# Token embedding, state-space scan mixer, normalisation and expert MLP with GELU

A Trainium2 kernel in raw Bass, and a series of changes to it. Each change is traced through the code, then its result is given.

The kernel takes eight batches of 512 tokens through an embedding gather, a scan over `X`, a mixer, an attention-like map and a two-layer expert MLP. Each engine runs its own program; rounds `j` from -3 upward stagger the batches, so one round handles `xh` for batch `j + 3`, the residual `h` for batch `j + 2`, `xa` and `xaT_p` for batch `j + 1`, and the first MLP layer for batch `j`. The tensor engine writes eight PSUM banks that are reused across stages, the scalar engine copies or applies GELU out of them, and the vector engine forms low-order parts, sums and reciprocals. Counting semaphores order every hand-over of a bank or buffer between engines.

## The inputs

The reference program's inputs, by name, type and shape:

~~~text
x: int32 [8, 512]
L0_tok_emb_weight: float32 [125, 128]
L0_tok_conv_weight: float32 [128, 1, 2]
L0_attn_init_states: float32 [4, 64]
L0_attn_A: float32 [64, 64]
L0_attn_B: float32 [128, 256]
L0_attn_C: float32 [256, 128]
L0_attn_D: float32 [128, 128]
L0_ffn_ln_g: float32 [128]
L0_ffn_ln_b: float32 [128]
L0_ffn_attn_w: float32 [128, 128]
L0_ffn_attn_b: float32 [128]
L0_ffn_gate_w: float32 [8, 128]
L0_ffn_fc1_w: float32 [8, 512, 128]
L0_ffn_fc1_b: float32 [8, 512]
L0_ffn_fc2_w: float32 [8, 128, 512]
L0_ffn_fc2_b: float32 [8, 128]
L0_ffn_next_w: float32 [128, 128]
L0_ffn_next_b: float32 [128]
~~~

## The kernel

This version passes the check below. Parts that the changes do not touch are left out, as marked.

~~~python
from contextlib import ExitStack
import concourse.bass as bass
import numpy as np
from concourse import mybir
ALU = mybir.AluOpType
ACT = mybir.ActivationFunctionType
AX = mybir.AxisListType
F32 = mybir.dt.float32
BF16 = mybir.dt.bfloat16
F32R = mybir.dt.float32r
I32 = mybir.dt.int32
P = 128
NB = 8
L = 512
T = 16
NCH = L // T
NG = 2
GB = NB // NG
VOC = 125
NH, DH = 4, 64
NP = NH * DH // P
CH = 128
NE, HID = 8, 512
HC = HID // P
TQ = P // NCH
NQ = T // TQ
EXT = T + 1
HALF = L // 2
QMAX = 127.0
EPS = 1e-5
ROUND = 12582912.0
E2 = float(np.exp(np.float32(2.0)))
NS = 2
LEVELS = NCH.bit_length() - 1
POWERS = (1, 2, 3, 4, 8, 12, 16)
HID_SLOTS = 4
RUN = 4
RUNS = T // RUN
DVE_ROUND = NB - 2
HT_SLOTS = 4
LAG = 4
PA_COLS = dict(a=P, at=P, b=NP * P, bt=NP * P, init=NP, ln_g=1, ln_b=1, attn_b=1, next_b=1,
               fc1_b=NE * HC, fc2_b=NE)
PC_COLS = dict(ident=P, iota=1, swap=P)
PB_COLS = dict(nw=CH, c=NP * CH, d=CH, attn=CH)
def spans(cols):
    out, at = {}, 0
    for name, n in cols.items():
        out[name] = slice(at, at + n)
        at += n
    return out, at
PA, PA_N = spans(PA_COLS)
PB, PB_N = spans(PB_COLS)
PC, PC_N = spans(PC_COLS)
def build(nc, ids, emb, conv, pack_a, pack_b, pack_c, fc1, fc2, out):
    with ExitStack() as ctx:
        def sb(name, shape, dt=F32):
            return ctx.enter_context(nc.sbuf_tensor(name, shape, dt))
        def sem(name):
            return ctx.enter_context(nc.semaphore(name))
# ... lines 61 to 91 left out
        with ExitStack() as scan_only:
            def sb_scan(name, shape):
                return scan_only.enter_context(nc.sbuf_tensor(name, shape, F32))
# ... lines 95 to 105 left out
        X = sb("X", [P, NG, NP * GB, EXT, NCH])
# ... lines 107 to 115 left out
        with ExitStack() as early:
            def sb_early(name, shape, dt=F32):
                return early.enter_context(nc.sbuf_tensor(name, shape, dt))
# ... lines 119 to 130 left out
        bank = [ctx.enter_context(nc.psum_tensor(f"bank{n}", [P, 512], F32)) for n in range(8)]
# ... lines 132 to 168 left out
        def power(n):
            return pw[:, POWERS.index(n), :]
        def powers(n0, n1):
            return pw[:, POWERS.index(n0):POWERS.index(n1) + 1, :].rearrange("p n m -> p (n m)")
        def late(a):
            return late_b[:, a].rearrange("p n m -> p (n m)")
        def b_then(a, n):
            return pa[:, PA["b"]][:, a * P:(a + 1) * P] if n == 0 else late_b[:, a, n - 1, :]
        a1, a1t = pa[:, PA["a"]], pa[:, PA["at"]]
        b_t = [pa[:, PA["bt"]][:, a * P:(a + 1) * P] for a in range(NP)]
# ... lines 179 to 185 left out
        N_LATE = 6
        N_CARRY = 9
# ... lines 188 to 194 left out
        N_POW = len(prep)
        N_PREP = N_POW + 1
        PARTS = ((0, 0), (1, 0), (0, 1))
        def step_of(n):
            return power(T) if n == 0 else pk[:, n - 1, :]
        def carry_bank(g, n):
            return bank[(2, 5)[g]][:, 0:NP * GB * n].rearrange("p (a k) -> p a k", k=n)
        def ks_src(g, lv):
            return X[:, g, :, 0, 0:NCH - 2 ** lv]
        def ks_dst(g, lv):
            return X[:, g, :, 0, 2 ** lv:NCH]
        def every_run(g, a, at):
            return X[:, g, a * GB:(a + 1) * GB, at:at + T - RUN + 1:RUN, :]
        def u_runs(g, q):
            return uT[:, g * GB:(g + 1) * GB, q:q + T - RUN + 1:RUN, :]
        def scan_bank(a):
            return bank[6 + a][:]
        def expert(b, half):
            return (2 * b + half) % NE
        U_DVE = (2, 2, 2, 2, 2, 4, 4, 4)
        PREP_ROUND = ((1, 0), (1, 0), (1, 0), (1, 1), (1, 1), (1, 2), (1, 1), (1, 1), (1, 1), (1, 0))
        FUSED_FRONT = 4
        MIXER = 8
        PLAN = {
# ... lines 219 to 222 left out
        ORDER = (0, 1, MIXER, 2, 3, 4, 5, 6, 7)
        assert sum(map(sum, PREP_ROUND)) == N_POW
        def prep_tasks(b, after):
            first = sum(map(sum, PREP_ROUND[:b])) + (PREP_ROUND[b][0] if after else 0)
            return range(first, first + PREP_ROUND[b][after])
        def numbered(plan):
            done, out = dict(fuse=FUSED_FRONT, run=RUN, carry=0, input=0, step=0), {}
            for j, places in plan.items():
                for n in ORDER:
                    out[j, n] = []
                    for name in places[n]:
                        out[j, n].append((name, done[name]))
                        done[name] += 1
            assert done == dict(fuse=NE, run=NP * RUN, carry=1 + LEVELS + RUNS, input=NP * (RUN - 1), step=NP * (RUN - 1))
            return out
        plan = numbered(PLAN)
        def scan_work(j, n):
            return plan[j, n]
        def fuse_bank(e):
            return bank[(0, 1, 4, 5, 2, 3, 4, 3)[e]]
        def out_bank(b, half):
            if b == NB - 1:
                return bank[half]
            return bank[0 if b == NB - 3 else 7]
        LAST = 8 * (NB - 1)
        def wait_high(engine, part):
            k = part - LAST
            if k < 0:
                engine.wait_ge(hid_ready, part + 1)
            elif k % 2 == 0:
                engine.wait_ge(last_hi_act, k // 2 + 1)
            else:
                engine.wait_ge(hid_ready, LAST + k // 2 + 1)
        def wait_low(engine, part):
            k = part - 8 * DVE_ROUND
            if k < 0:
                engine.wait_ge(hid_lo_ready, part + 1)
            elif part >= LAST:
                engine.wait_ge(hid_lo_dve, (LAST - 8 * DVE_ROUND) // 2 + part - LAST + 1)
            elif k % 2 == 0:
                engine.wait_ge(hid_lo_ready, 8 * DVE_ROUND + k // 2 + 1)
            else:
                engine.wait_ge(hid_lo_dve, k // 2 + 1)
        with nc.Block() as block:
            @block.sync
            def _(sp):
# ... lines 269 to 272 left out
                sp.dma_start(pb[:], pack_b).then_inc(ld_pb, 16)
                sp.dma_start(fc2_w[:].rearrange("p (e m) -> p e m", e=NE), fc2).then_inc(ld_fc2, 16)
                sp.dma_start(fc1_w[:], fc1).then_inc(ld_fc1, 16)
                for b in range(NB - 1):
                    if b < NB - 2:
                        sp.wait_ge(res_ready, b + 1)
                    else:
                        sp.wait_ge(late_res_ready, 1)
                    sp.dma_start(out[b], res[:, b % 2, :]).then_inc(stored[b % 2], 16)
                for half in range(2):
                    b, s = NB - 1, slice(half * HALF, (half + 1) * HALF)
                    sp.wait_ge(last_res_ready, half + 1)
                    sp.dma_start(out[b][:, s], res[:, b % 2, s]).then_inc(stored[b % 2], 16)
# ... lines 286 to 288 left out
            def _(pool):
# ... lines 290 to 294 left out
                def chained(ins):
                    link[0] += 1
                    ins.then_inc(pool_link, 1)
                    pool.wait_ge(pool_link, link[0])
                pool.wait_ge(pool_const, 4)
                pool.wait_ge(ld_pc, 16)
                nc.gpsimd.tensor_copy(ident_b[:], ident).then_inc(ids_ready, 1)
                pool.wait_ge(ld_ids, 16)
                nc.gpsimd.tensor_copy(ids_b[0:NB, :], ids_i[:]).then_inc(ids_ready, 1)
# ... lines 304 to 322 left out
                for j in range(-3, NB):
                    for n in range(8):
# ... lines 325 to 344 left out
                        if n == 3 and 0 <= b < NB:
# ... lines 346 to 350 left out
                            if b >= 2:
                                pool.wait_ge(xa_ready, b - 1)
                            r0, r1, part = rstd2[:, b, 0, :], rstd2[:, b, 1, :], ratio2[:, b % 2]
                            nc.gpsimd.tensor_tensor(shift2[:, b % 2], mv2[:, b, :, 0], r0, ALU.mult)
# ... lines 355 to 357 left out
            def _(act):
# ... lines 359 to 362 left out
                def copy_out_prep(t):
                    act.wait_ge(prep_done, t + 1)
                    src = bank[4 + t % 2]
                    if t < N_POW:
                        dst = prep[t][0]
                        nc.scalar.activation(dst, src[:, 0:dst.shape[1]], ACT.Copy).then_inc(prep_ready, 1)
                    else:
                        nc.scalar.activation(attn_m[:], src[:, P:P + CH], ACT.Copy)
                        nc.scalar.activation(attn_c[:], src[:, 0:1], ACT.Identity, bias=pa[:, PA["attn_b"]])
                        nc.scalar.activation(out_c[:], src[:, 1:1 + NE], ACT.Identity,
                                             bias=pa[:, PA["next_b"]]).then_inc(prep_ready, 1)
                def copy_fused(e):
                    act.wait_ge(fused_done, e + 1)
                    nc.scalar.activation(out_p[0][:, e, :], fuse_bank(e)[:], ACT.Copy).then_inc(fused_ready, 1)
                def copy_runs(g, a):
                    act.wait_ge(run_done[g], a + 1)
                    nc.scalar.activation(every_run(g, a, RUN), scan_bank(a).rearrange("p (b r k) -> p b r k", b=GB, k=NCH),
                                         ACT.Copy).then_inc(run_ready[g], 1)
                def copy_state(g, n):
                    q, a = divmod(n, NP)
                    act.wait_ge(state_done[g], n + 1)
                    nc.scalar.activation(every_run(g, a, q + 1), scan_bank(a).rearrange("p (b r k) -> p b r k", b=GB, k=NCH),
                                         ACT.Copy).then_inc(x_ready[g], 1)
                act.wait_ge(ld_pa, 32)
                for b in range(NB + 2):
# ... lines 388 to 398 left out
                    for t in prep_tasks(b, 1):
                        copy_out_prep(t)
                    if 1 <= b <= NB and U_DVE[b - 1] < NQ:
                        act.wait_ge(rstd1_ready, b)
                        if b == 1:
# ... lines 404 to 421 left out
                def scan_copies(j, n):
                    for what, i in scan_work(j, n):
                        if what == "fuse":
                            copy_fused(i)
                        if what == "run" and i % RUN == RUN - 1:
                            copy_runs(1, i // RUN)
                        if what == "step":
                            copy_state(1, i)
                def gelu_out(j):
# ... lines 431 to 435 left out
                    for half in range(2):
                        if last_batch:
                            act.wait_ge(o_done, 2 * j + half + 1)
                        e = expert(j, half)
                        s = slice(half * HALF, (half + 1) * HALF)
                        last = nc.scalar.activation(gel[:, j % 2, s], out_bank(j, half)[:, s], ACT.Gelu,
                                                    bias=out_c[:, e:e + 1])
                        if last_batch or half == 1:
                            last.then_inc(gel_ready, 1)
                for j in range(-3, NB):
                    for n in range(8):
                        if j < 0:
                            scan_copies(j, n)
                        if n == LAG - 1 and j >= 1:
                            gelu_out(j - 1)
                        if j >= 0:
                            m, (half, c) = 8 * j + n, divmod(n, HC)
                            act.wait_ge(fc1_done, m + 1)
                            if m >= HID_SLOTS:
                                wait_low(act, m - HID_SLOTS)
                            if j >= 1:
                                act.wait_ge(o_done, 2 * (j - 1) + half + 1)
                            e = expert(j, half)
                            bias = pa[:, PA["fc1_b"]][:, e * HC + c:e * HC + c + 1]
                            src = bank[5 + n % 2][:, 0:HALF]
                            full = nc.scalar.activation(hid_f[:, m % HID_SLOTS, :], src, ACT.Gelu, bias=bias)
                            if j < DVE_ROUND:
                                nc.scalar.activation(hid_p[0][:, half, c, :], src, ACT.Gelu,
                                                     bias=bias).then_inc(hid_ready, 1)
                            else:
                                full.then_inc(full_ready, 1)
                            if j == NB - 1 and n % 2 == 0:
                                nc.scalar.activation(hid_p[0][:, half, c, :], src, ACT.Gelu,
                                                     bias=bias).then_inc(last_hi_act, 1)
                        if n == 1 and j < 0:
                            scan_copies(j, MIXER)
                        b = j + 1
                        if n == 1 and 0 <= b < NB:
                            act.wait_ge(xa_t_done, b + 1)
                            if b >= 2:
                                act.wait_ge(fc1_done, 8 * (b - 1))
                            nc.scalar.activation(
                                xaT_p[0][:, b % 2, :, :].rearrange("p s (i k) -> p s i k", i=T),
                                bank[3][:].rearrange("p (i s k) -> p s i k", i=T, s=2),
                                ACT.Identity, bias=attn_c[:]).then_inc(xaT_ready, 1)
                        b = j + 2
                        if n == 3 and 0 <= b < NB:
                            act.wait_ge(h_t_done, b + 1)
                            if b >= HT_SLOTS:
                                act.wait_ge(res_ready, b + 1 - HT_SLOTS)
                            nc.scalar.activation(hT[:, b % HT_SLOTS, :], bank[4][:], ACT.Copy).then_inc(hT_ready, 1)
                gelu_out(NB - 1)
            @block.vector
            def _(dve):
                link = [0]
                def chained(ins):
                    link[0] += 1
                    ins.then_inc(dve_link, 1)
                    dve.wait_ge(dve_link, link[0])
# ... lines 495 to 518 left out
                def one_hot(b):
                    dve.wait_ge(idb_done, b + 1)
                    if b >= 2:
                        dve.wait_ge(gat_done, b - 1)
                    src = bank[b % 2][0:VOC, :]
                    nc.vector.tensor_scalar(onehot[:, b % 2, NCH:], src, float(VOC - 1), pc[0:VOC, PC["iota"]],
                                            ALU.min, ALU.is_equal)
                    nc.vector.tensor_scalar(onehot[:, b % 2, 1:NCH], src[:, L - NCH:L - 1], float(VOC - 1),
                                            pc[0:VOC, PC["iota"]], ALU.min, ALU.is_equal).then_inc(oh_ready, 1)
                def statistics(b, st, st_ready, mv, mv_ready):
                    for q in range(NQ):
                        last = nc.vector.bn_stats(st[:, b % 2, q, :], h[:, b, q * CH:(q + 1) * CH])
                    last.then_inc(st_ready, 1)
                    dve.wait_ge(st_ready, b + 1)
                    for q in range(NQ):
                        last = nc.vector.bn_aggr(mv[:, b, q, :], st[:, b % 2, q, :])
                    last.then_inc(mv_ready, 1)
# ... lines 536 to 555 left out
                def ends_add(g):
                    dve.wait_ge(ends_done[g], 1)
                    nc.vector.tensor_tensor(X[:, g, :, 0, 1:NCH], X[:, g, :, T, 0:NCH - 1], carry_bank(g, NCH - 1),
                                            ALU.add).then_inc(ends_ready[g], 1)
                def ks_add(g, lv):
                    dve.wait_ge(ks_done[g], lv + 1)
                    nc.vector.tensor_tensor(ks_dst(g, lv), ks_dst(g, lv), carry_bank(g, NCH - 2 ** lv),
                                            ALU.add).then_inc(ks_ready[g], 1)
                def last_add(g, r):
                    dve.wait_ge(last_done[g], r + 1)
                    at = X[:, g, :, RUN * (r + 1), :]
                    nc.vector.tensor_tensor(at, at, carry_bank(g, NCH), ALU.add).then_inc(last_ready[g], 1)
                def fused_lo(e):
                    dve.wait_ge(fused_ready, e + 1)
                    nc.vector.tensor_tensor(out_p[1][:, e, :], fuse_bank(e)[:], out_p[0][:, e, :].bitcast(F32),
                                            ALU.subtract).then_inc(fused_lo_ready, 1)
                def carry_add(g, n):
                    if n == 0:
                        ends_add(g)
                    elif n <= LEVELS:
                        ks_add(g, n - 1)
                    else:
                        last_add(g, n - 1 - LEVELS)
                for n in range(1 + LEVELS + RUNS):
                    if n == 2:
                        dve.wait_ge(ld_pb, 16)
                        dve.wait_ge(ld_pa, 32)
                        nc.vector.tensor_scalar(attn_g[:], pb[:, PB["attn"]], pa[:, PA["ln_g"]], None,
                                                ALU.mult).then_inc(attn_g_ready, 1)
                        nc.vector.tensor_scalar(centre[:], ident, -1.0 / CH, None, ALU.add).then_inc(centre_ready, 1)
                    carry_add(0, n)
                    if n in (3, 4, 8, 9):
                        fused_lo((3, 4, 8, 9).index(n))
                def scan_part(j, places):
                    for n in places:
                        for what, i in scan_work(j, n):
                            if what == "carry":
                                carry_add(1, i)
                        for what, i in scan_work(j, n):
                            if what == "fuse":
                                fused_lo(i)
                def high_parts(j, places):
                    if DVE_ROUND <= j < NB:
                        for n in places:
                            half, c = divmod(n, HC)
                            m = 8 * j + n
                            dve.wait_ge(full_ready, m + 1 - 8 * DVE_ROUND)
                            dve.wait_ge(o_done, 2 * (j - 1) + half + 1)
                            if j < NB - 1 or n % 2 == 1:
                                nc.vector.tensor_copy(hid_p[0][:, half, c, :],
                                                      hid_f[:, m % HID_SLOTS, :]).then_inc(hid_ready, 1)
                            if j == NB - 1 or n % 2 == 1:
                                wait_high(dve, m)
                                nc.vector.tensor_tensor(hid_p[1][:, half, c, :], hid_f[:, m % HID_SLOTS, :],
                                                        hid_p[0][:, half, c, :].bitcast(F32),
                                                        ALU.subtract).then_inc(hid_lo_dve, 1)
                for j in range(-3, NB + 1):
                    b = j + 1
                    if 0 <= b < NB:
# ... lines 615 to 625 left out
                        for q in range(NQ):
                            s = slice(q * CH, (q + 1) * CH)
                            last = nc.vector.tensor_scalar(xa[:, s], bank[4][:, s], rstd2[:, b, 1, q:q + 1],
                                                           shift2[:, b % 2, q:q + 1], ALU.mult, ALU.subtract)
                        last.then_inc(xa_ready, 1)
                    if j < 0:
                        scan_part(j, [0])
                    b = j + 3
                    if b < NB:
# ... lines 635 to 640 left out
                            last = nc.vector.tensor_reduce(amax[:, b % 2, a, :], X[:, g, a * GB + bb, 1:EXT, :], AX.X, ALU.max,
                                                           apply_absolute_value=True, apply_transpose=True)
                        last.then_inc(amax_ready, 1)
                    if j < 0:
                        scan_part(j, [1, MIXER])
                    high_parts(j, range(0, 2))
                    b = j + 1
                    if 0 <= b < NB:
                        dve.wait_ge(xaT_ready, b + 1)
                        if b >= 2:
                            dve.wait_ge(fc1_done, 8 * (b - 1))
                        for half in range(2):
                            view = "p (i k) -> p i k"
                            last = nc.vector.scalar_tensor_tensor(
                                out=xaT_p[1][:, b % 2, half, :].rearrange(view, i=T),
                                in0=bank[3][:].rearrange("p (i s k) -> p s i k", i=T, s=2)[:, half],
                                scalar=attn_c[:],
                                in1=xaT_p[0][:, b % 2, half, :].bitcast(F32).rearrange(view, i=T),
                                op0=ALU.add, op1=ALU.subtract)
                        last.then_inc(xaT_lo_ready, 1)
                    b = j + 2
                    if 0 <= b < NB:
                        dve.wait_ge(y_done, b + 1)
                        nc.vector.tensor_tensor(h[:, b, :], h[:, b, :], bank[2][:], ALU.add).then_inc(h2_ready, 1)
                        dve.wait_ge(h2_ready, b + 1)
                        statistics(b, st2, st2_ready, mv2, mv2_ready)
                        if b >= 2:
                            dve.wait_ge(ratio2_ready, b - 1)
                        dve.wait_ge(mv2_ready, b + 1)
                        v, t = mv2[:, b, :, 1], spread2[:, b % 2]
                        nc.vector.tensor_scalar(t[:, 0, :], v, EPS, None, ALU.add)
                        nc.vector.tensor_scalar(t[:, 1, :], v, 1.0 + EPS, EPS * EPS, ALU.mult,
                                                ALU.add).then_inc(v2_ready, 1)
                    if j < 0:
                        scan_part(j, [2, 3])
                    high_parts(j, range(2, 4))
                    b = j + 3
                    if b < NB:
                        g, bb = divmod(b, GB)
                        if b == 0:
                            dve.wait_ge(fc1_split, NE)
                        dve.wait_ge(amax_ready, b + 1)
                        dve.wait_ge(swap_done, b + 1)
                        nc.vector.tensor_tensor(peak[:], amax[:, b % 2], bank_sw.rearrange("p (a i) -> p a i", a=NP),
                                                ALU.max).then_inc(peak_ready, 1)
                        dve.wait_ge(peak_ready, b + 1)
                        chained(nc.vector.reciprocal(rcp[:], peak[:]))
                        for a in range(NP):
                            last = nc.vector.transpose(bank[a][:].rearrange("p (i k) -> p i k", k=NCH),
                                                       rcp[:, a, :].unsqueeze(2).broadcast_to([P, T, NCH]))
                        chained(last)
                        if b >= 2:
                            dve.wait_ge(y_done, b - 1)
                        for a in range(NP):
                            nc.vector.scalar_tensor_tensor(
                                out=xh[:, b % 2, a, :], in0=X[:, g, a * GB + bb, 1:EXT, :].rearrange("p i k -> p (i k)"),
                                scalar=E2, in1=bank[a][:], op0=ALU.mult, op1=ALU.mult).then_inc(xh_ready, 1)
                    if j < 0:
                        scan_part(j, [4, 5])
                    high_parts(j, range(4, 6))
                    if j == NB:
                        o = j - 1
                        dve.wait_ge(gel_ready, o + 1)
                        dve.wait_ge(hT_ready, o + 1)
                        if o >= 2:
                            dve.wait_ge(stored[o % 2], 16 * (o // 2))
                        for n, s in enumerate([slice(0, 1), slice(1, 2)]):
                            if n == 1:
                                dve.wait_ge(gel_ready, NB + 1)
                            view = "p (s i k) -> p s i k"
                            nc.vector.tensor_tensor(
                                res[:, o % 2, :].rearrange(view, s=2, i=T)[:, s],
                                gel[:, o % 2, :].rearrange(view, s=2, i=T)[:, s],
                                hT[:, o % HT_SLOTS, :].rearrange("p (i s k) -> p s i k", s=2, i=T)[:, s],
# ... lines 715 to 725 left out
                    if j < 0:
                        scan_part(j, [6, 7])
                    high_parts(j, range(6, 8))
            @block.tensor
            def _(pe):
                mm = nc.tensor.matmul
                def prepare(t):
                    if t >= 2:
                        pe.wait_ge(prep_ready, t - 1)
                    dst = bank[4 + t % 2]
                    if t < N_POW:
                        out_, lhs, rhs, need = prep[t]
                        if need > max(t - 1, 0):
                            pe.wait_ge(prep_ready, need)
                        last = mm(dst[:, 0:out_.shape[1]], lhs, rhs, start=True, stop=True)
                    else:
                        pe.wait_ge(ld_pb, 16)
                        mm(dst[:, 0:1], pb[:, PB["attn"]], pa[:, PA["ln_b"]], start=True, stop=True)
                        mm(dst[:, 1:1 + NE], pb[:, PB["nw"]], pa[:, PA["fc2_b"]], start=True, stop=True)
                        pe.wait_ge(centre_ready, 1)
                        pe.wait_ge(attn_g_ready, 1)
                        last = mm(dst[:, P:P + CH], centre[:], attn_g[:], start=True, stop=True)
                    last.then_inc(prep_done, 1)
                def fuse_piece(e, c):
                    if c == 0:
# ... lines 751 to 760 left out
                        if e in (6, 7):
                            pe.wait_ge(fused_lo_ready, (3, 6)[e - 6])
                    last = mm(fuse_bank(e)[:, c * CH:(c + 1) * CH], fc2_w[:, e * HID + c * P:e * HID + (c + 1) * P],
                              pb[:, PB["nw"]], start=True, stop=True)
                    if c == HC - 1:
                        last.then_inc(fused_done, 1)
                def fuse(e):
                    for c in range(HC):
                        fuse_piece(e, c)
                def spread_ids(b):
                    if b >= 2:
                        pe.wait_ge(oh_ready, b - 1)
                    mm(bank[b % 2][0:VOC, :], ident_b[:, b:b + 1].broadcast_to([P, VOC]), ids_b[:], start=True,
                       stop=True).then_inc(idb_done, 1)
                def gather(b):
                    pe.wait_ge(oh_ready, b + 1)
                    if b >= 1:
                        pe.wait_ge(h_ready, b)
                    for q in range(NQ):
                        for n, (tap, part) in enumerate([(0, 0), (0, 1), (1, 0), (1, 1)]):
                            at = (q * TQ + tap) * NCH
                            last = mm(bank[2][:, q * CH:(q + 1) * CH], onehot[:, b % 2, at:at + P], tab[:, part, tap, :],
                                      start=(n == 0), stop=(n == 3))
                    last.then_inc(gat_done, 1)
                def transpose_u(b):
                    pe.wait_ge(u_ready, b + 1)
                    pe.wait_ge(u_act_ready, sum(n < NQ for n in U_DVE[:b + 1]))
                    if b >= 1:
                        pe.wait_ge(uT_ready, b)
                    for q in range(NQ):
                        s = slice(q * CH, (q + 1) * CH)
                        last = nc.tensor.transpose(bank[3][:, s], u[:, b % 2, s], ident)
                    last.then_inc(u_t_done, 1)
# ... lines 794 to 806 left out
                def ends(g):
                    pe.wait_ge(run_ready[g], NP)
                    if g == 0:
                        pe.wait_ge(prep_ready, N_CARRY)
                        pe.wait_ge(h_ready, NB)
                    else:
                        pe.wait_ge(fused_lo_ready, 4)
                    for r in range(RUNS - 1):
                        last = mm(carry_bank(g, NCH - 1), power(T - RUN * (r + 1)), X[:, g, :, RUN * (r + 1), 0:NCH - 1],
                                  start=(r == 0), stop=(r == RUNS - 2))
                    last.then_inc(ends_done[g], 1)
                def ks_step(g, lv):
                    if lv == 0:
                        pe.wait_ge(init_ready, NG * NP)
                        pe.wait_ge(ends_ready[g], 1)
                    else:
                        pe.wait_ge(ks_ready[g], lv)
                        if lv == 1:
                            pe.wait_ge(prep_ready, N_POW)
                    mm(carry_bank(g, NCH - 2 ** lv), step_of(lv), ks_src(g, lv), start=True, stop=True).then_inc(ks_done[g], 1)
                def last_step(g, r):
                    if r == 0:
                        pe.wait_ge(ks_ready[g], LEVELS)
                    else:
                        pe.wait_ge(last_ready[g], r)
                    mm(carry_bank(g, NCH), power(RUN), X[:, g, :, RUN * r, :], start=True, stop=True).then_inc(last_done[g], 1)
                def carry_step(g, n):
                    if n == 0:
                        ends(g)
                    elif n <= LEVELS:
                        ks_step(g, n - 1)
                    else:
                        last_step(g, n - 1 - LEVELS)
                def state_input(g, n):
                    q, a = divmod(n, NP)
                    if q >= 1:
                        pe.wait_ge(x_ready[g], n - 1)
                    elif a == 0:
                        if g == 0:
                            pe.wait_ge(run_ready[1], 1)
                        else:
                            pe.wait_ge(x_ready[0], NP * (RUN - 2) + 1)
                    else:
                        pe.wait_ge(run_ready[g], NP)
                    mm(scan_bank(a), b_then(a, 0), u_runs(g, q), start=True, stop=False)
                def state_step(g, n):
                    q, a = divmod(n, NP)
                    if n == 0:
                        pe.wait_ge(last_ready[g], RUNS - 1)
                    mm(scan_bank(a), a1, every_run(g, a, q), start=False, stop=True).then_inc(state_done[g], 1)
                pe.wait_ge(ld_pc, 16)
                pe.wait_ge(amax_e_ready, 1)
                nc.tensor.transpose(bank[6][:, 0:VOC], amax_e[:].broadcast_to([VOC, P]),
                                    ident[0:VOC, 0:VOC]).then_inc(amax_t_done, 1)
                pe.wait_ge(pool_const, 4)
                pe.wait_ge(taps_ready, 1)
                mm(bank[7][:, 0:2 * CH + 1], ones1[:], taps[:], start=True, stop=True).then_inc(taps_done, 1)
                pe.wait_ge(ids_ready, 2)
                spread_ids(0)
# ... lines 866 to 901 left out
                    state_input(0, n)
                    state_step(0, n)
                def swap_quadrants(b):
                    pe.wait_ge(amax_ready, b + 1)
                    if b == 0:
                        pe.wait_ge(fused_lo_ready, 1)
                    else:
                        pe.wait_ge(xh_ready, NP * b)
                    mm(bank_sw, pc[:, PC["swap"]], amax[:, b % 2].rearrange("p a i -> p (a i)"), start=True,
                       stop=True).then_inc(swap_done, 1)
                def mixer_out(b, q):
                    if q == 0:
                        pe.wait_ge(xh_ready, 2 * b + 2)
                        if b >= 1:
                            pe.wait_ge(h2_ready, b)
                        else:
                            pe.wait_ge(fused_lo_ready, 5)
                    dst = bank[2][:, q * CH:(q + 1) * CH]
                    mm(dst, uT[:, b, q * TQ:(q + 1) * TQ, :].rearrange("p i k -> p (i k)"), pb[:, PB["d"]],
                       start=True, stop=False)
                    for a in range(NP):
                        last = mm(dst, xh[:, b % 2, a, q * P:(q + 1) * P], pb[:, PB["c"]][:, a * CH:(a + 1) * CH],
                                  start=False, stop=(a == NP - 1))
                    if q == NQ - 1:
                        last.then_inc(y_done, 1)
                def transpose_h(b):
                    pe.wait_ge(h2_ready, b + 1)
                    if b == 0:
                        pe.wait_ge(fused_lo_ready, 7)
                    else:
                        pe.wait_ge(xa_ready, b)
                    for q in range(NQ):
                        s = slice(q * CH, (q + 1) * CH)
                        last = nc.tensor.transpose(bank[4][:, s], h[:, b, s], ident)
                    last.then_inc(h_t_done, 1)
                def attn(b):
                    pe.wait_ge(hT_ready, b + 1)
                    for q in range(NQ):
                        s = slice(q * CH, (q + 1) * CH)
                        last = mm(bank[4][:, s], hT[:, b % HT_SLOTS, s], attn_m[:], start=True, stop=True)
                    last.then_inc(attn_done, 1)
                def transpose_xa(b):
                    pe.wait_ge(xa_ready, b + 1)
                    if b == 0:
                        pe.wait_ge(fused_lo_ready, NE)
                    else:
                        pe.wait_ge(xaT_lo_ready, b)
                    for q in range(NQ):
                        s = slice(q * CH, (q + 1) * CH)
                        last = nc.tensor.transpose(bank[3][:, s], xa[:, s], ident)
                    last.then_inc(xa_t_done, 1)
                def fc1_part(b, n):
                    half, c = divmod(n, HC)
                    e = expert(b, half)
                    if n == 0:
                        pe.wait_ge(xaT_ready, b + 1)
                        if b == 0:
                            pe.wait_ge(fc1_split, NE)
                            pe.wait_ge(x_ready[1], NP * (RUN - 1))
                            pe.wait_ge(last_ready[1], RUNS)
                            pe.wait_ge(fused_lo_ready, NE)
                    before = 8 * b + n - 2
                    if before >= LAST and n % 2 == 0:
                        wait_high(pe, before)
                    elif before >= 8 * DVE_ROUND:
                        pe.wait_ge(full_ready, before + 1 - 8 * DVE_ROUND)
                    elif before >= 0:
                        pe.wait_ge(hid_ready, before + 1)
                    for k, (w, m) in enumerate(PARTS):
                        if n == 0 and m == 1:
                            pe.wait_ge(xaT_lo_ready, b + 1)
                        last = mm(bank[5 + n % 2][:, 0:HALF], fc1_p[w][:, e * HID + c * P:e * HID + (c + 1) * P],
                                  xaT_p[m][:, b % 2, half, :], start=(k == 0), stop=(k == len(PARTS) - 1))
                    last.then_inc(fc1_done, 1)
                def out_part(part):
                    b, n = divmod(part, 8)
                    half, c = divmod(n, HC)
                    e = expert(b, half)
                    if n == 0:
                        if b == NB - 3:
                            pe.wait_ge(xh_ready, NP * NB)
                        if b >= NB - 3:
                            pe.wait_ge(gel_ready, b - 1)
                        elif b >= 1:
                            pe.wait_ge(gel_ready, b)
                    wait_high(pe, part)
                    for k, (w, m) in enumerate(PARTS):
                        if m == 1:
                            wait_low(pe, part)
                        last = mm(out_bank(b, half)[:, half * HALF:(half + 1) * HALF], out_p[w][:, e, c * CH:(c + 1) * CH],
                                  hid_p[m][:, half, c, :], start=(c == 0 and k == 0),
                                  stop=(c == HC - 1 and k == len(PARTS) - 1))
                    if c == HC - 1:
                        last.then_inc(o_done, 1)
                def fill(j, n):
                    if j < 0:
                        for what, i in scan_work(j, n):
                            if what == "fuse":
                                fuse(i)
                            else:
                                {"run": run_piece, "carry": carry_step, "input": state_input, "step": state_step}[what](1, i)
                    else:
                        if n == LAG - 1 and j >= 1:
                            out_part(8 * j + n - LAG)
                        fc1_part(j, n)
                        if n != LAG - 1 and 8 * j + n >= LAG:
                            out_part(8 * j + n - LAG)
                for j in range(-3, NB):
# ... lines 1010 to 1036 left out
def kernel(x, L0_tok_emb_weight, L0_tok_conv_weight, L0_attn_init_states, L0_attn_A, L0_attn_B, L0_attn_C,
# ... lines 1038 to 1044 left out
    def diag(a):
        out = np.zeros((P, P), a.dtype)
        out[:DH, :DH] = a
        out[DH:, DH:] = a
        return out
    A = f(L0_attn_A)
# ... lines 1051 to 1071 left out
    args = {n: nc.dram_tensor(f"in_{n}", a.shape, mybir.dt.from_np(a.dtype), kind="ExternalInput").ap()
            for n, a in arrays.items()}
    out = nc.dram_tensor("out", (NB, P, L), F32, kind="ExternalOutput").ap()
# ... lines 1075 to 1079 left out
~~~

## The check

Each version is built for the chip and then run in the instruction-level simulator with its race detector on. The run must end, and the outputs must be finite and agree with the reference within bounds. A version can fail by a data race (a PSUM bank conflict among them), a semaphore race, a deadlock, NaN or inf, wrong values, a read of memory that it has not written, or a refusal by the build. The simulator fills memory that was never written with NaN and refuses most reads of bytes that still belong to an earlier tile.

## Change 1, to the kernel above

~~~diff
--- before.py
+++ after.py
@@ -240,6 +240,8 @@
             return plan[j, n]
         def fuse_bank(e):
             return bank[(0, 1, 4, 5, 2, 3, 4, 3)[e]]
+        def fc1_bank(m):
+            return bank[(5, 6, 3)[m % 3]]
         def out_bank(b, half):
             if b == NB - 1:
                 return bank[half]
@@ -457,7 +459,7 @@
                                 act.wait_ge(o_done, 2 * (j - 1) + half + 1)
                             e = expert(j, half)
                             bias = pa[:, PA["fc1_b"]][:, e * HC + c:e * HC + c + 1]
-                            src = bank[5 + n % 2][:, 0:HALF]
+                            src = fc1_bank(m)[:, 0:HALF]
                             full = nc.scalar.activation(hid_f[:, m % HID_SLOTS, :], src, ACT.Gelu, bias=bias)
                             if j < DVE_ROUND:
                                 nc.scalar.activation(hid_p[0][:, half, c, :], src, ACT.Gelu,
@@ -476,7 +478,7 @@
                                 act.wait_ge(fc1_done, 8 * (b - 1))
                             nc.scalar.activation(
                                 xaT_p[0][:, b % 2, :, :].rearrange("p s (i k) -> p s i k", i=T),
-                                bank[3][:].rearrange("p (i s k) -> p s i k", i=T, s=2),
+                                bank[4][:].rearrange("p (i s k) -> p s i k", i=T, s=2),
                                 ACT.Identity, bias=attn_c[:]).then_inc(xaT_ready, 1)
                         b = j + 2
                         if n == 3 and 0 <= b < NB:
@@ -653,7 +655,7 @@
                             view = "p (i k) -> p i k"
                             last = nc.vector.scalar_tensor_tensor(
                                 out=xaT_p[1][:, b % 2, half, :].rearrange(view, i=T),
-                                in0=bank[3][:].rearrange("p (i s k) -> p s i k", i=T, s=2)[:, half],
+                                in0=bank[4][:].rearrange("p (i s k) -> p s i k", i=T, s=2)[:, half],
                                 scalar=attn_c[:],
                                 in1=xaT_p[0][:, b % 2, half, :].bitcast(F32).rearrange(view, i=T),
                                 op0=ALU.add, op1=ALU.subtract)
@@ -929,7 +931,7 @@
                     if b == 0:
                         pe.wait_ge(fused_lo_ready, 7)
                     else:
-                        pe.wait_ge(xa_ready, b)
+                        pe.wait_ge(xaT_lo_ready, b)
                     for q in range(NQ):
                         s = slice(q * CH, (q + 1) * CH)
                         last = nc.tensor.transpose(bank[4][:, s], h[:, b, s], ident)
@@ -942,13 +944,9 @@
                     last.then_inc(attn_done, 1)
                 def transpose_xa(b):
                     pe.wait_ge(xa_ready, b + 1)
-                    if b == 0:
-                        pe.wait_ge(fused_lo_ready, NE)
-                    else:
-                        pe.wait_ge(xaT_lo_ready, b)
                     for q in range(NQ):
                         s = slice(q * CH, (q + 1) * CH)
-                        last = nc.tensor.transpose(bank[3][:, s], xa[:, s], ident)
+                        last = nc.tensor.transpose(bank[4][:, s], xa[:, s], ident)
                     last.then_inc(xa_t_done, 1)
                 def fc1_part(b, n):
                     half, c = divmod(n, HC)
@@ -960,8 +958,8 @@
                             pe.wait_ge(x_ready[1], NP * (RUN - 1))
                             pe.wait_ge(last_ready[1], RUNS)
                             pe.wait_ge(fused_lo_ready, NE)
-                    before = 8 * b + n - 2
-                    if before >= LAST and n % 2 == 0:
+                    before = 8 * b + n - 3
+                    if before >= LAST and (before - LAST) % 2 == 0:
                         wait_high(pe, before)
                     elif before >= 8 * DVE_ROUND:
                         pe.wait_ge(full_ready, before + 1 - 8 * DVE_ROUND)
@@ -970,7 +968,7 @@
                     for k, (w, m) in enumerate(PARTS):
                         if n == 0 and m == 1:
                             pe.wait_ge(xaT_lo_ready, b + 1)
-                        last = mm(bank[5 + n % 2][:, 0:HALF], fc1_p[w][:, e * HID + c * P:e * HID + (c + 1) * P],
+                        last = mm(fc1_bank(8 * b + n)[:, 0:HALF], fc1_p[w][:, e * HID + c * P:e * HID + (c + 1) * P],
                                   xaT_p[m][:, b % 2, half, :], start=(k == 0), stop=(k == len(PARTS) - 1))
                     last.then_inc(fc1_done, 1)
                 def out_part(part):
~~~

The change rotates the `fc1_part` outputs over banks 5, 6 and 3 and moves the `transpose_xa` output to `bank[4]`, with waits changed to match. Two things are to be checked: whether each `fc1_part` waits for every read of the part three earlier, and whether `transpose_h`, `attn` and `transpose_xa` each write `bank[4]` only after its previous contents are read, with no circular wait.

`fc1_bank(m)` picks bank 5, 6 or 3 by `m % 3`, so part `m` overwrites part `m - 3`, the new `before`. The scalar engine reads parts 0 to 47 twice; the second read raises `hid_ready`, awaited at `before + 1`. Parts 48 to 55 and the odd parts of round 7 are read once, raising `full_ready`, awaited at `before - 47`. Even parts from 56 are read twice, the second raising `last_hi_act`, and `(before - LAST) % 2 == 0` sends exactly those to `wait_high`. Ahead of parts 0 to 2, `fc1_part(0, 0)` waits for `fused_lo_ready` at 8, `last_ready[1]` at 4 and `x_ready[1]` at 6, which frees banks 3, 5 and 6.

On `bank[4]`, `attn(b)` waits for `hT_ready` at `b + 1` and `transpose_xa(b)` for `xa_ready` at `b + 1`, each the read of the previous contents. `transpose_h(b)` waits for `xaT_lo_ready` at `b`; that vector read itself followed `xaT_ready` at `b`, the scalar read.

The vector engine emits it ahead of the addition raising `h2_ready` to `b + 1`, already awaited, so no circle arises.

Verdict: it passes the check.

Result: the version passed the check.

## Change 2, on top of change 1

~~~diff
--- before.py
+++ after.py
@@ -930,8 +930,8 @@
                     pe.wait_ge(h2_ready, b + 1)
                     if b == 0:
                         pe.wait_ge(fused_lo_ready, 7)
-                    else:
-                        pe.wait_ge(xaT_lo_ready, b)
+                    elif b >= 2:
+                        pe.wait_ge(xaT_lo_ready, b - 1)
                     for q in range(NQ):
                         s = slice(q * CH, (q + 1) * CH)
                         last = nc.tensor.transpose(bank[4][:, s], h[:, b, s], ident)
~~~

The change makes `transpose_h(b)` wait for one batch fewer on `xaT_lo_ready`, and for `b == 1` not at all. Two things are to be checked: whether `h2_ready` at `b + 1` can be reached only after the vector engine's `xaT_p[1]` computation for batch `b - 1` has read `bank[4]`, and whether the scalar engine's `xaT_p[0]` read of that bank is also complete by then.

`transpose_h(b)` still begins with `pe.wait_ge(h2_ready, b + 1)`. The vector engine raises that count in round `b - 2`, in the block under `b = j + 2`. Earlier in the same round, under `b = j + 1`, stand the two `scalar_tensor_tensor` calls that read `bank[4]` for batch `b - 1`. The Trainium skill's PSUM page states that the VectorE queue is strict FIFO, so the addition comes after those reads. For `b == 1`, round -1 reads batch 0 from `bank[4]` and then raises `h2_ready` to 2. For `b == 7`, round 5 reads batch 6 and then raises it to 8, although the named `xaT_lo_ready` count of 6 reaches only batch 5.

Ahead of its own read for batch `b - 1`, the vector engine executes `dve.wait_ge(xaT_ready, b + 1)` with its local `b` one lower, so it waits for count `b`. The scalar engine raises `xaT_ready` once per batch, on the activation that reads all of `bank[4]` into `xaT_p[0]`. That read therefore precedes the vector read, the `h` addition and the transpose. `transpose_h(0)` keeps its `fused_lo_ready` wait at 7.

Verdict: it passes the check.

Result: the version passed the check.

## Change 3, on top of change 1

~~~diff
--- before.py
+++ after.py
@@ -931,7 +931,7 @@
                     if b == 0:
                         pe.wait_ge(fused_lo_ready, 7)
                     else:
-                        pe.wait_ge(xaT_lo_ready, b)
+                        pe.wait_ge(xa_ready, b)
                     for q in range(NQ):
                         s = slice(q * CH, (q + 1) * CH)
                         last = nc.tensor.transpose(bank[4][:, s], h[:, b, s], ident)
~~~

The change makes `transpose_h(b)` for `b >= 1` wait on `xa_ready` instead of `xaT_lo_ready`, at the same count `b`. Two things are to be checked: whether the scalar engine's read of `bank[4]` into `xaT_p[0]` for batch `b - 1` is complete before `transpose_h(b)` writes there, and whether the wait on `h2_ready` places the vector engine's `xaT_p[1]` read before that write.

`xa_ready` reaches `b` at the top of round `b - 2`, when the vector engine has read the `attn` output of batch `b - 1`. `transpose_xa(b - 1)` waits for that same count before it writes `bank[4]`, so this count alone covers neither reader of the transposed `xa`. The scalar reader is the activation into `xaT_p[0]`, which raises `xaT_ready` to `b` when it completes. Later in round `b - 2` the vector engine waits for exactly that count before its own `scalar_tensor_tensor` pair reads `bank[4]`. Whatever follows that pair on the vector engine thus follows the scalar read too.

The pair is followed, still in round `b - 2`, by the `tensor_tensor` that adds `bank[2]` into `h[:, b, :]` and raises `h2_ready` to `b + 1`. By the Trainium skill's PSUM page the VectorE queue is strict FIFO, so this addition comes behind the pair. `transpose_h(b)` opens with `pe.wait_ge(h2_ready, b + 1)`. For `b == 1` that is count 2 from round -1, behind batch 0's pair; for `b == 7` it is count 8 from round 5, behind batch 6's pair. Both reads of `bank[4]` are over before the transpose writes it.

Verdict: it passes the check.

Result: the version passed the check.
